# A change to a kernel

A Trainium2 kernel in raw Bass for eight cores. Each change is traced through the code before it is run; then its result is given, and at the end why.

## The inputs

The reference program's inputs, by name, type and shape, before any split over the cores:

~~~text
L0_attn_x: float32 [4, 1024, 256]
L0_attn_g_norm: float32 [256]
L0_attn_Wq: float32 [256, 2048]
L0_attn_Wkv: float32 [256, 256]
L0_attn_Wout: float32 [2048, 256]
L0_attn_g_out: float32 [256]
L0_ffn_w_gate: int8 [256, 1024]
L0_ffn_w_up: int8 [256, 1024]
L0_ffn_w_down: int8 [1024, 256]
L0_ffn_s_gate: float32 [1024]
L0_ffn_s_up: float32 [1024]
L0_ffn_s_down: float32 [256]
~~~

## The kernel

This version passes the check below. Parts that the changes do not touch are left out, as marked.

~~~python
import concourse.bass as bass
from concourse import mybir
from contextlib import ExitStack
CORES = 8
def bass_mqa_postln_swiglu_core(nc, x, g_norm, w_q, w_kv, w_out, g_out,
                                w_gate, w_up, w_down, s_gate, s_up, s_down, out):
    F32, F32R, I8 = mybir.dt.float32, mybir.dt.float32r, mybir.dt.int8
    ALU, ACT, AX = mybir.AluOpType, mybir.ActivationFunctionType, mybir.AxisListType
    w_gate, w_up, w_down = (w.bitcast(I8) for w in (w_gate, w_up, w_down))
    P = 128
    T, D = x.shape
    OWN = out.shape[0]
    DH = w_kv.shape[1] // 2
    H = w_q.shape[1] // DH
    INTER = w_gate.shape[1]
    assert DH == P and D == 2 * P and T == 2 * OWN
    C = D // P
    NT, HT = T // P, OWN // P
    W = 2 * OWN
    UH = NT // 2
    PAIRS = H // 2
    STEPS = 2 * UH
    UNITS = PAIRS * STEPS
    NB = 4
    AHEAD = 2
    KO = INTER // P
    NF = 4
    LAG = 4
    B = 32
    QUADS = P // B
    LN_EPS, L2_EPS, SCALE = 1e-5, 1e-12, 16.0
    Q_EPS = L2_EPS / (SCALE * SCALE)
    PASSES = ((0, 1), (1, 0), (0, 0))
    SPLIT = 3
    WHOLE = H - SPLIT
    ITEMS = WHOLE + 2 * SPLIT
    LAST = UNITS - SPLIT * UH
    FULL = UNITS - 4
    HQ = OWN // 2
    PT = HT // 2
    HALVES = 2
    AT_Q, AT_DEN_ODD, AT_Y_ODD, AT_DEN_EVEN, AT_Y_EVEN = 0, 1, 2, 3, 6
    AT_SCALE, AT_TURN, AT_MOVED, AT_QT = (2, 3), (3, 4), (4, 5), (5, 6)
    x_v = x.rearrange("(g p t) d -> g p t d", p=P, t=PT)
    wq_v = w_q.rearrange("(c p) (k n) -> k p c n", p=P, k=PAIRS)
    wo_v = w_out.rearrange("(k h p) d -> k p h d", p=P, h=2)
    out_v = out.rearrange("(g p t) d -> g t p d", p=P, t=PT)
    with ExitStack() as top:
        def sem(name):
            return top.enter_context(nc.semaphore(name))
        def sb(name, shape, dt, where=None):
            return (where or top).enter_context(nc.sbuf_tensor(name, shape, dt))
        ps_s = [top.enter_context(nc.psum_tensor(f"ps_s{i}", [P, W], F32)) for i in range(2)]
        ps_aux = top.enter_context(nc.psum_tensor("ps_aux", [P, W], F32))
        ps_out = top.enter_context(nc.psum_tensor("ps_out", [P, W], F32))
        ident = sb("ident", [P, P], F32)
        half_neg = sb("half_neg", [P, NT], F32)
        ln_eps, k_eps, q_eps = (sb(f"{n}_eps", [P, NT], F32) for n in ("ln", "k", "q"))
        silu_out = sb("silu_out", [P, 1], F32)
        stats = sb("stats", [P, NT, 6], F32)
        mv = sb("mv", [P, NT, 2], F32)
        var_eps = sb("var_eps", [P, NT], F32)
        rstd = sb("rstd", [P, NT], F32)
        sumsq = sb("sumsq", [P, NT], F32)
        sumsq_eps = sb("sumsq_eps", [P, NT], F32)
        rnorm = sb("rnorm", [P, NT], F32)
        k_sumsq = sb("k_sumsq", [P, NT], F32)
        k_sumsq_eps = sb("k_sumsq_eps", [P, NT], F32)
        k_rnorms = sb("k_rnorms", [P, NT], F32)
        g_col = sb("g_col", [P, C], F32)
        g_out_b = sb("g_out_b", [P, D], F32)
        wkv = [sb(f"wkv_{s}", [P, C, 2 * DH], F32R) for s in ("hi", "lo")]
        wq_raw = [sb(f"wq_raw{i}", [P, C, 2 * DH], F32) for i in range(2)]
        wq = [[sb(f"wq{i}_{s}", [P, C, 2 * DH], F32R) for s in ("hi", "lo")] for i in range(2)]
        wo_raw = [sb(f"wo_raw{i}", [P, 2, D], F32) for i in range(2)]
        wo = [[sb(f"wo{i}_{s}", [P, 2, D], F32R) for s in ("hi", "lo")] for i in range(2)]
        x_own = sb("x_own", [P, HT, D], F32)
        xnT = [sb(f"xnT_{s}", [P, C, T], F32R) for s in ("hi", "lo")]
        kT = [sb(f"kT_{s}", [P, T], F32R) for s in ("hi", "lo")]
        v = [sb(f"v_{s}", [P, NT, DH], F32R) for s in ("hi", "lo")]
        v32 = sb("v32", [P, NT, DH], F32)
        qT = [[sb(f"qT{i}_{s}", [P, 2, OWN], F32R) for s in ("hi", "lo")] for i in range(2)]
        sum_a, sum_b = sb("sum_a", [P, W], F32), sb("sum_b", [P, W], F32)
# ... lines 84 to 88 left out
        acc_y = sb("acc_y", [P, HT, D], F32)
        q_turns = sb("q_turns", [P, 2, OWN], F32)
        qT32 = sb("qT32", [P, 2, OWN], F32)
        q_kept = [nc.dram_tensor(f"q_kept{hd}", [P, OWN], F32).ap() for hd in range(2)]
        wi8 = [sb(f"wi8_{s}", [P, C, INTER], I8) for s in ("gate", "up")]
# ... lines 94 to 97 left out
        with ExitStack() as early:
            x_other = sb("x_other", [P, HT, D], F32, early)
            xhat = sb("xhat", [P, NT, D], F32, early)
            k32 = sb("k32", [P, NT, DH], F32, early)
            k_sq = sb("k_sq", [P, NT, DH], F32, early)
            warm = sb("warm", [P, OWN], F32R, early)
            wkv_raw = sb("wkv_raw", [P, C, 2 * DH], F32, early)
        wg = [sb(f"w_{s}", [P, C, INTER], F32R) for s in ("gate", "up")]
        wd = sb("w_down", [P, KO, D], F32R)
        with ExitStack() as attn:
            p_hi = [sb(f"p_hi{i}", [P, W], F32R, attn) for i in range(NB)]
            p_lo = [sb(f"p_lo{i}", [P, W], F32R, attn) for i in range(NB)]
            q32, q_sq = sb("q32", [P, W], F32, attn), sb("q_sq", [P, W], F32, attn)
            p32 = [sb(f"p32_{i}", [P, W], F32, attn) for i in range(NB)]
        x2 = sb("x2", [P, HT, D], F32)
# ... lines 113 to 124 left out
        xt_mm, xt_hi, xt_lo = map(sem, ("xt_mm", "xt_hi", "xt_lo"))
        kv_mm, k_squared, v_hi, v_lo, v_joined, k_sum, k_eps_added, k_rnorm, k_normed = map(
            sem, ("kv_mm", "k_squared", "v_hi", "v_lo", "v_joined", "k_sum", "k_eps_added", "k_rnorm", "k_normed"))
        kt_mm, kt_hi, kt_lo = map(sem, ("kt_mm", "kt_hi", "kt_lo"))
        q_mm, q_squared, q_copied, q_sum, q_eps_added, q_rnorm, q_normed = map(
            sem, ("q_mm", "q_squared", "q_copied", "q_sum", "q_eps_added", "q_rnorm", "q_normed"))
        qt_mm, qt_hi, qt_lo = map(sem, ("qt_mm", "qt_hi", "qt_lo"))
        q_scaled, q_turned = map(sem, ("q_scaled", "q_turned"))
        qt_moved = [sem(f"qt_moved{hd}") for hd in range(2)]
        qt_kept = [sem(f"qt_kept{hd}") for hd in range(2)]
        MOVED = 16
        s_mm, p_done, p_lo_done, pv_mm = map(sem, ("s_mm", "p_done", "p_lo_done", "pv_mm"))
# ... lines 137 to 148 left out
        CONSTS, F_DMAS, F_CASTS = 6, 6, 6
        AT_START, AT_X = 11, (2, 4)
        def item_of(n):
            if n < LAST:
                return n // UH, n % UH
            return WHOLE + (n - LAST) // 2, (n - LAST) % 2
        def columns(e):
            if e < WHOLE:
                return slice(0, OWN)
            g = (e - WHOLE) // SPLIT
            return slice(g * HQ, (g + 1) * HQ)
        def head(e):
            return e if e < WHOLE else WHOLE + (e - WHOLE) % SPLIT
        def tiles(e):
            return range(columns(e).start // P, columns(e).stop // P)
        def bank(e):
            c = columns(e)
            return slice((e % 2) * OWN + c.start, (e % 2) * OWN + c.stop)
        def units_done(e):
            return UH * (e + 1) if e < WHOLE else LAST + 2 * (e - WHOLE + 1)
        def den_ps(e):
            start = 0 if e < WHOLE else OWN
            return ps_aux[:, start:start + P * len(tiles(e))].rearrange("p (t n) -> p t n", n=P)
        def y_ps(e):
            return ps_aux if e < ITEMS - 1 else ps_out
        def half(i):
            return slice(i * HT, (i + 1) * HT)
        def keys(i):
            return slice(i * OWN, (i + 1) * OWN)
        def x_tiles(g):
            return (x_own, x_other)[g // 2][:, (g % 2) * PT:(g % 2 + 1) * PT, :]
        def x_cols(g):
            return slice(g * HQ, (g + 1) * HQ)
        def xt_ps(g):
            return (ps_s[0], ps_aux)[g // 2][:, (g % 2) * OWN:(g % 2 + 1) * OWN].rearrange("p (c t) -> p c t", c=C)
        def q_step(k, hd=1):
            return hd + 1 if k == 0 else k + 2
        def q_sums(of, k, hd):
            return of[:, :] if k else of[:, :].rearrange("p (t h) -> p h t", h=2)[:, hd]
        def by_pe(k):
            return k in (0, PAIRS - 1)
        def pe_turns(k, hd):
            return hd + 1 if k == 0 else 2 + hd + 1
        def dma_turns(k):
            return k if k < PAIRS - 1 else PAIRS - 2
        def q_blocks(hd):
            return q32[:, :].rearrange("p (t h j b) -> p h j t b", h=2, t=HT, b=B)[:, hd]
        def turned(hd):
            return q_turns[:, hd, :].rearrange("p (j t b) -> p j t b", j=QUADS, t=HT)
        def moved(hd):
            return qT32[:, hd, :].rearrange("p (i t b) -> p t i b", i=QUADS, t=HT)
        def by_tile(of):
            return of.rearrange("p (t i b) -> p t i b", t=HT, i=QUADS)
        def q_units(of, k, hd):
            return (of[:, :].rearrange("p (n d) -> p n d", d=DH) if k else
                    of[:, :].rearrange("p (t h d) -> p h t d", h=2, d=DH)[:, hd])
        def down_out(t):
            return (ps_out, ps_aux)[t // PT][:, (t % PT) * OWN:(t % PT) * OWN + D]
        def x2t_ps(g):
            return (ps_s[1], ps_aux)[g][:, OWN:W].rearrange("p (c t) -> p c t", c=C)
        def gate_up_ps(u, m):
            start = (u % 2) * OWN + m * HQ
            return ps_s[(u // 2) % 2][:, start:start + HQ]
        def chunk(u):
            return divmod(u, KO)
        block = top.enter_context(nc.Block())
        @block.sync
        def _(sp):
            for g in range(2):
                sp.dma_start(x_tiles(g), x_v[g]).then_inc(x_loaded[g], 16)
            sp.dma_start(wq_raw[0][:, :, :], wq_v[0]).then_inc(wq_loaded[0], 16)
            sp.dma_start(wkv_raw[:, :, :], w_kv.rearrange("(c p) n -> p c n", p=P)).then_inc(wkv_loaded, 16)
            sp.wait_ge(x_loaded[1], 16)
            for g in range(2, NT // PT):
                sp.dma_start(x_tiles(g), x_v[g]).then_inc(x_loaded[g], 16)
            sp.wait_ge(wkv_loaded, 16)
            sp.dma_start(wq_raw[1][:, :, :], wq_v[1]).then_inc(wq_loaded[1], 16)
            for k in range(2):
                sp.dma_start(wo_raw[k][:, :, :], wo_v[k]).then_inc(wo_loaded[k], 16)
            sp.dma_start(wi8[0][:, :, :], w_gate.rearrange("(c p) n -> p c n", p=P)).then_inc(f_loaded, 16)
            sp.dma_start(wi8[1][:, :, :], w_up.rearrange("(c p) n -> p c n", p=P)).then_inc(f_loaded, 16)
            sp.dma_start(wd8[:, :, :], w_down.rearrange("(k p) n -> p k n", p=P)).then_inc(f_loaded, 16)
            sp.dma_start(sg_col[:, :], s_gate.rearrange("(k p) -> p k", p=P), allow_slow_non_contiguous=True).then_inc(f_loaded, 16)
            sp.dma_start(su_col[:, :], s_up.rearrange("(k p) -> p k", p=P), allow_slow_non_contiguous=True).then_inc(f_loaded, 16)
            sp.dma_start(sd_b[:, :], s_down.rearrange("(a d) -> a d", a=1).partition_broadcast(P)).then_inc(f_loaded, 16)
            sp.dma_start(g_out_b[:, :], g_out.rearrange("(a d) -> a d", a=1).partition_broadcast(P)).then_inc(g_out_loaded, 16)
            def wq_load(k):
                sp.wait_ge(wq_lo, k - 1)
                sp.dma_start(wq_raw[k % 2][:, :, :], wq_v[k]).then_inc(wq_loaded[k % 2], 16)
            def wo_load(k):
                sp.wait_ge(wo_lo, k - 1)
                sp.dma_start(wo_raw[k % 2][:, :, :], wo_v[k]).then_inc(wo_loaded[k % 2], 16)
            def q_move(k, hd):
                sp.wait_ge(q_turned, 2 * (k - 1) + hd + 1)
                if k >= 2:
                    sp.wait_ge(qt_lo, 2 * (k - 1) + hd + 1)
                for i in range(QUADS):
                    sp.dma_start(q_kept[hd].rearrange("(j a) (i n) -> i a j n", a=B, i=QUADS)[i],
                                 q_turns[i * B:(i + 1) * B, hd, :].rearrange("a (j n) -> a j n", j=QUADS)).then_inc(qt_kept[hd], 16)
                sp.wait_ge(qt_kept[hd], 16 * QUADS * k)
                sp.dma_start(qT32[:, hd, :], q_kept[hd]).then_inc(qt_moved[hd], 16)
            wq_load(2)
            wo_load(2)
            wq_load(3)
            for k in range(PAIRS - 2):
                for hd in range(2):
                    q_move(k + 1, hd)
                if k + 3 < PAIRS:
                    wo_load(k + 3)
                if k + 4 < PAIRS:
                    wq_load(k + 4)
            for t in range(HT):
                sp.wait_ge(y_done, t + 1)
                sp.dma_start(out_v[t // PT, t % PT], y[:, t, :]).then_inc(y_stored, 16)
            sp.wait_ge(y_stored, 16 * HT)
        @block.gpsimd
        def _(pool):
            nc.gpsimd.memset(ident[:, :], 0.0).then_inc(const_ready, 1)
            nc.gpsimd.memset(half_neg[:, :], -0.5).then_inc(const_ready, 1)
            for to, eps in ((ln_eps, LN_EPS), (k_eps, L2_EPS), (q_eps, Q_EPS)):
                nc.gpsimd.memset(to[:, :], eps).then_inc(const_ready, 1)
            pool.wait_ge(const_ready, CONSTS - 1)
            nc.gpsimd.affine_select(out=ident[:, :], in_=ident[:, :], compare_op=ALU.not_equal, fill=1.0,
                                    base=0, pattern=[[-1, P]], channel_multiplier=1).then_inc(const_ready, 1)
            def rsqrt(to, eps_to, of, eps, cols, ready, added, done, value):
                n = cols.stop - cols.start
                pool.wait_ge(ready, value)
                nc.gpsimd.tensor_tensor(eps_to[:, cols], of, eps[:, 0:n], ALU.add).then_inc(added, 1)
                pool.wait_ge(added, value)
                nc.gpsimd.tensor_tensor(to[:, cols], eps_to[:, cols], half_neg[:, 0:n], ALU.pow).then_inc(done, 1)
            def x_rstds(g):
                tiles_g = slice(g * PT, (g + 1) * PT)
                rsqrt(rstd, var_eps, mv[:, tiles_g, 1], ln_eps, tiles_g, x_mv, x_eps, x_rstd, g + 1)
            def k_rsqrt(i):
                rsqrt(k_rnorms, k_sumsq_eps, k_sumsq[:, half(i)], k_eps, half(i), k_sum, k_eps_added, k_rnorm, i + 1)
            def q_rsqrt(k, hd=1):
                pool.wait_ge(q_sum, q_step(k, hd))
                n = NT if k else HT
                nc.gpsimd.tensor_tensor(q_sums(sumsq_eps, k, hd), q_sums(sumsq, k, hd), q_eps[:, 0:n], ALU.add).then_inc(q_eps_added, 1)
                pool.wait_ge(q_eps_added, q_step(k, hd))
                nc.gpsimd.tensor_tensor(q_sums(rnorm, k, hd), q_sums(sumsq_eps, k, hd), half_neg[:, 0:n], ALU.pow).then_inc(q_rnorm, 1)
            def wq_split(k):
                pool.wait_ge(wq_hi, k + 1)
                nc.gpsimd.tensor_tensor(wq[k % 2][1][:, :, :], wq_raw[k % 2][:, :, :], wq[k % 2][0][:, :, :], ALU.subtract).then_inc(wq_lo, 1)
# ... lines 293 to 304 left out
            def row_rstds(g, i):
                cols = slice(g * PT, (g + 1) * PT)
                rsqrt(rstd, var_eps, mv[:, cols, 1], ln_eps, cols, post_mv, post_eps, post_rstd, 2 * g + i + 1)
# ... lines 308 to 313 left out
        def _(act):
            def wq_split(k):
                act.wait_ge(wq_loaded[k % 2], 16 * (k // 2 + 1))
                if k >= 2:
                    act.wait_ge(q_mm, k - 1)
                act.activation(wq[k % 2][0][:, :, :], wq_raw[k % 2][:, :, :], ACT.Copy).then_inc(wq_hi, 1)
            def wo_split(k):
                act.wait_ge(wo_loaded[k % 2], 16 * (k // 2 + 1))
                if k >= 2:
                    act.wait_ge(y_mm, 2 * (k - 1))
                act.activation(wo[k % 2][0][:, :, :], wo_raw[k % 2][:, :, :], ACT.Copy).then_inc(wo_hi, 1)
            def cast(i):
                if i < 4:
                    to, of = wg[i // 2][:, i % 2, :], wi8[i // 2][:, i % 2, :]
                else:
                    to, of = (w[:, (i - 4) * (KO // 2):(i - 3) * (KO // 2), :] for w in (wd, wd8))
                act.activation(to, of, ACT.Copy).then_inc(f_cast, 1)
            def x_evac(g):
                act.wait_ge(xt_mm, g + 1)
                for c in range(C):
                    ins = act.activation(xnT[0][:, c, x_cols(g)], xt_ps(g)[:, c, :], ACT.Copy, scale=g_col[:, c:c + 1])
                ins.then_inc(xt_hi, 1)
            def kv_evac(i, ps):
                act.wait_ge(kv_mm, i + 1)
                kv = ps[:, :].rearrange("p (t n) -> p t n", n=2 * DH)
                act.activation(k_sq[:, half(i), :], kv[:, :, 0:DH], ACT.Square).then_inc(k_squared, 1)
                act.activation(v[0][:, half(i), :], kv[:, :, DH:2 * DH], ACT.Copy).then_inc(v_hi, 1)
            def kt_evac(i, ps):
                act.wait_ge(kt_mm, i + 1)
                act.activation(kT[0][:, keys(i)], ps, ACT.Copy).then_inc(kt_hi, 1)
            def q_evac(k, ps):
                act.wait_ge(q_mm, k + 1)
                if k >= 2:
                    act.wait_ge(q_turned, 2 * (k - 1))
                for hd in range(1 if k else 2):
                    act.activation(q_units(q_sq, k, hd), q_units(ps, k, hd), ACT.Square).then_inc(q_squared, 1)
                act.activation(q32[:, :], ps[:, :], ACT.Copy).then_inc(q_copied, 1)
            def q_scale(k, hd):
                act.wait_ge(q_rnorm, q_step(k))
                for t in range(HT):
                    u = 2 * t + hd
                    ins = act.activation(q32[:, u * DH:(u + 1) * DH], q32[:, u * DH:(u + 1) * DH], ACT.Copy, scale=rnorm[:, u:u + 1])
                ins.then_inc(q_scaled, 1)
            def qt_moved_evac(k, hd):
                act.wait_ge(qt_moved[hd], MOVED * dma_turns(k))
                act.activation(by_tile(qT[k % 2][0][:, hd, :]), moved(hd), ACT.Copy).then_inc(qt_hi, 1)
            def qt_evac(k, hd, ps):
                act.wait_ge(qt_mm, pe_turns(k, hd))
                act.activation(qT[k % 2][0][:, hd, :], ps, ACT.Copy).then_inc(qt_hi, 1)
            def exps(n):
                act.wait_ge(s_mm, n + 1)
                if n >= NB:
                    act.wait_ge(pv_mm, n + 1 - NB)
                    e, j = item_of(n - NB)
                    if e < WHOLE:
                        act.wait_ge(a_done, 3 * e + max(j, 1))
                    else:
                        act.wait_ge(half_done, e - WHOLE + 1)
                if n >= FULL:
                    act.activation(p32[n % NB][:, :], ps_s[n % 2][:, :], ACT.Exp, scale=SCALE).then_inc(p_done, 1)
                    return
                act.activation(p32[n % NB][:, :], ps_s[n % 2][:, :], ACT.Exp, scale=SCALE)
                act.activation(p_hi[n % NB][:, :], ps_s[n % 2][:, :], ACT.Exp, scale=SCALE).then_inc(p_done, 1)
            def out_split(e):
                act.wait_ge(pv_mm, units_done(e))
                if e >= 2:
                    act.wait_ge(y_mm, e - 1)
                act.activation(oT[e % 2][0][:, columns(e)], ps_out[:, bank(e)], ACT.Copy).then_inc(ot_hi, 1)
            act.dma_start(g_col[:, :], g_norm.rearrange("(c p) -> p c", p=P), allow_slow_non_contiguous=True).then_inc(g_loaded, 16)
            wq_split(0)
            act.wait_ge(g_loaded, 16)
            x_evac(0)
            act.wait_ge(wkv_loaded, 16)
            act.activation(wkv[0][:, :, :], wkv_raw[:, :, :], ACT.Copy).then_inc(wkv_hi, 1)
            x_evac(1)
            q_evac(0, ps_s[1])
            x_evac(2)
            kv_evac(0, ps_out)
            qt_evac(0, 0, ps_s[0][:, 0:OWN])
            x_evac(3)
            wq_split(1)
            kt_evac(0, ps_s[1][:, 0:OWN])
            qt_evac(0, 1, ps_s[1][:, OWN:W])
            kv_evac(1, ps_aux)
            exps(0)
            kt_evac(1, ps_out[:, OWN:W])
            exps(1)
            wo_split(0)
            for k in range(PAIRS - 2):
                for s in range(STEPS):
                    n = STEPS * k + s + AHEAD
                    if s == 0 and k >= 1:
                        out_split(2 * k - 1)
                    if s == 0 and k + 2 < PAIRS:
                        wq_split(k + 2)
                    if s == UH:
                        out_split(2 * k)
                    if s == AT_Q:
                        q_evac(k + 1, ps_aux)
                    exps(n)
                    if s in AT_SCALE:
                        q_scale(k + 1, AT_SCALE.index(s))
                    if s in AT_MOVED:
                        qt_moved_evac(k + 1, AT_MOVED.index(s))
                    if s == 5:
                        wo_split(k + 1)
                    if k == 1 and s == 1:
                        act.wait_ge(f_loaded, 16 * F_DMAS)
                    if k >= 1 and s in (1, 7) and 2 * (k - 1) + s // 6 < F_CASTS:
                        cast(2 * (k - 1) + s // 6)
            k, n = PAIRS - 2, LAST - UH
            out_split(2 * k - 1)
            q_evac(k + 1, ps_aux)
            exps(n + 2)
            exps(n + 3)
            exps(LAST)
            for hd in range(2):
                qt_evac(k + 1, hd, ps_aux[:, hd * OWN:(hd + 1) * OWN])
            exps(LAST + 1)
            out_split(2 * k)
            exps(LAST + 2)
            exps(LAST + 3)
            wo_split(k + 1)
            for e in range(WHOLE, ITEMS - 2):
                out_split(e)
                for i in range(2):
                    exps(LAST + 2 * (e - WHOLE) + 4 + i)
            act.activation(silu_out[:, :], half_neg[:, 0:1], ACT.Silu)
            out_split(ITEMS - 2)
            def x2_evac(g):
                act.wait_ge(x2t_mm, g + 1)
                act.activation(x2T[0][:, :, g * HQ:(g + 1) * HQ], x2t_ps(g), ACT.Copy).then_inc(x2t_hi, 1)
            def hidden_hi(u):
                g, o = chunk(u)
                act.wait_ge(h_done, u + 1)
                act.activation(h[0][:, o, g * HQ:(g + 1) * HQ], h32[u % NF][:, :], ACT.Copy).then_inc(h_hi, 1)
            x2_evac(0)
            out_split(ITEMS - 1)
            for u in range(HALVES * KO):
                if u == KO:
                    x2_evac(1)
# ... lines 455 to 461 left out
            hidden_hi(HALVES * KO - 1)
        @block.vector
        def _(dve):
            def x_norm(g):
                dve.wait_ge(x_loaded[g], 16)
                for t in range(PT):
                    ins = nc.vector.bn_stats(stats[:, g * PT + t, :], x_tiles(g)[:, t, :])
                ins.then_inc(x_stats, 1)
                dve.wait_ge(x_stats, g + 1)
                for t in range(g * PT, (g + 1) * PT):
                    ins = nc.vector.bn_aggr(mv[:, t, :], stats[:, t, :])
                ins.then_inc(x_mv, 1)
            def x_apply(g):
                dve.wait_ge(x_rstd, g + 1)
                for t in range(PT):
                    n = g * PT + t
                    ins = nc.vector.tensor_scalar(xhat[:, n, :], x_tiles(g)[:, t, :], mv[:, n, 0:1], rstd[:, n:n + 1],
                                                  ALU.subtract, ALU.mult)
                ins.then_inc(x_hat, 1)
            def x_split(g):
                dve.wait_ge(xt_hi, g + 1)
                for c in range(C):
                    ins = nc.vector.scalar_tensor_tensor(out=xnT[1][:, c, x_cols(g)], in0=xt_ps(g)[:, c, :],
                                                         scalar=g_col[:, c:c + 1], in1=xnT[0][:, c, x_cols(g)],
                                                         op0=ALU.mult, op1=ALU.subtract)
                ins.then_inc(xt_lo, 1)
            def k_norm_sum(i):
                dve.wait_ge(k_squared, i + 1)
                nc.vector.tensor_reduce(k_sumsq[:, half(i)], k_sq[:, half(i), :], AX.X, ALU.add).then_inc(k_sum, 1)
            def k_norm(i, ps):
                dve.wait_ge(k_rnorm, i + 1)
                dve.wait_ge(v_hi, i + 1)
                kv = ps[:, :].rearrange("p (t n) -> p t n", n=2 * DH)
                nc.vector.tensor_tensor(k32[:, half(i), :], kv[:, :, 0:DH],
                                        k_rnorms[:, half(i)].unsqueeze(2).broadcast_to((P, HT, DH)), ALU.mult).then_inc(k_normed, 1)
            def v_split(i, ps):
                dve.wait_ge(v_hi, i + 1)
                kv = ps[:, :].rearrange("p (t n) -> p t n", n=2 * DH)
                nc.vector.tensor_tensor(v[1][:, half(i), :], kv[:, :, DH:2 * DH], v[0][:, half(i), :], ALU.subtract).then_inc(v_lo, 1)
            def v_join():
                dve.wait_ge(v_lo, 2)
                nc.vector.tensor_tensor(v32[:, :, :], v[0][:, :, :], v[1][:, :, :], ALU.add).then_inc(v_joined, 1)
            def kt_split(i, ps):
                dve.wait_ge(kt_hi, i + 1)
                nc.vector.tensor_tensor(kT[1][:, keys(i)], ps, kT[0][:, keys(i)], ALU.subtract).then_inc(kt_lo, 1)
            def q_norm_sum(k, hd=1):
                dve.wait_ge(q_squared, q_step(k, hd))
                if k >= 1:
                    dve.wait_ge(q_rnorm, q_step(k - 1))
                nc.vector.tensor_reduce(q_sums(sumsq, k, hd), q_units(q_sq, k, hd), AX.X, ALU.add).then_inc(q_sum, 1)
            def q_turn(k, hd):
                dve.wait_ge(q_scaled, 2 * (k - 1) + hd + 1)
                if k >= 2:
                    dve.wait_ge(qt_moved[hd], MOVED * (k - 1))
                nc.vector.transpose(turned(hd), q_blocks(hd)).then_inc(q_turned, 1)
            def qt_moved_split(k, hd):
                dve.wait_ge(qt_hi, 2 * k + hd + 1)
                nc.vector.tensor_tensor(by_tile(qT[k % 2][1][:, hd, :]), moved(hd), by_tile(qT[k % 2][0][:, hd, :]), ALU.subtract).then_inc(qt_lo, 1)
            def q_norm(k, hd=1):
                dve.wait_ge(q_rnorm, q_step(k, hd))
                dve.wait_ge(q_copied, k + 1)
                n = NT if k else HT
                nc.vector.tensor_tensor(q_units(q32, k, hd), q_units(q32, k, hd),
                                        q_sums(rnorm, k, hd).unsqueeze(2).broadcast_to((P, n, DH)), ALU.mult).then_inc(q_normed, 1)
            def qt_split(k, hd, ps):
                dve.wait_ge(qt_hi, 2 * k + hd + 1)
                nc.vector.tensor_tensor(qT[k % 2][1][:, hd, :], ps, qT[k % 2][0][:, hd, :], ALU.subtract).then_inc(qt_lo, 1)
            def p_split(n):
                dve.wait_ge(p_done, n + 1)
                if n >= NB:
                    dve.wait_ge(pv_mm, n + 1 - NB)
                nc.vector.tensor_tensor(p_lo[n % NB][:, :], p32[n % NB][:, :], p_hi[n % NB][:, :], ALU.subtract).then_inc(p_lo_done, 1)
            def sum_first_units(e):
                if e >= 1:
                    dve.wait_ge(p_summed, e)
                nc.vector.tensor_tensor(sum_a[:, :], p32[0][:, :], p32[1][:, :], ALU.add).then_inc(a_done, 1)
            def sum_unit(e, j):
                dve.wait_ge(a_done, 3 * e + j - 1)
                nc.vector.tensor_tensor(sum_a[:, :], sum_a[:, :], p32[j][:, :], ALU.add).then_inc(a_done, 1)
            def sum_fold(e):
                dve.wait_ge(a_done, 3 * e + 3)
                if e >= 2:
                    dve.wait_ge(den_mm, e - 1)
                nc.vector.tensor_tensor(p_sum[e % 2][:, :], sum_a[:, 0:OWN], sum_a[:, OWN:W], ALU.add).then_inc(p_summed, 1)
            def wq_split(k):
                dve.wait_ge(wq_hi, k + 1)
                nc.vector.tensor_tensor(wq[k % 2][1][:, :, :], wq_raw[k % 2][:, :, :], wq[k % 2][0][:, :, :], ALU.subtract).then_inc(wq_lo, 1)
            def wo_split(k):
                dve.wait_ge(wo_hi, k + 1)
                nc.vector.tensor_tensor(wo[k % 2][1][:, :, :], wo_raw[k % 2][:, :, :], wo[k % 2][0][:, :, :], ALU.subtract).then_inc(wo_lo, 1)
            def den_inverse(e):
                dve.wait_ge(den_mm, e + 1)
                ts = tiles(e)
                nc.vector.tensor_reduce(den[:, e % 2, ts.start:ts.stop], den_ps(e), AX.X, ALU.add).then_inc(den_sum, 1)
                dve.wait_ge(den_sum, e + 1)
                nc.vector.reciprocal(rden[:, e % 2, ts.start:ts.stop], den[:, e % 2, ts.start:ts.stop]).then_inc(den_inv, 1)
            def out_split(e):
                dve.wait_ge(ot_hi, e + 1)
                nc.vector.tensor_tensor(oT[e % 2][1][:, columns(e)], ps_out[:, bank(e)], oT[e % 2][0][:, columns(e)], ALU.subtract).then_inc(ot_lo, 1)
            def y_tile(e, t):
                first = (t - tiles(e).start) * D
                ps, r = y_ps(e)[:, first:first + D], rden[:, e % 2, t:t + 1]
                if e == 0:
                    return nc.vector.tensor_scalar(acc_y[:, t, :], ps, r, None, ALU.mult)
                return nc.vector.scalar_tensor_tensor(out=acc_y[:, t, :], in0=ps, scalar=r, in1=acc_y[:, t, :], op0=ALU.mult, op1=ALU.add)
            def y_add(e):
                dve.wait_ge(y_mm, e + 1)
                dve.wait_ge(den_inv, e + 1)
                if e >= 1:
                    dve.wait_ge(y_added, e)
                for t in tiles(e):
                    ins = y_tile(e, t)
                ins.then_inc(y_added, 1)
# ... lines 575 to 590 left out
            q_norm_sum(0, 1)
            q_norm(0, 0)
            x_split(2)
            k_norm_sum(0)
            qt_split(0, 0, ps_s[0][:, 0:OWN])
            q_norm(0, 1)
            k_norm(0, ps_out)
            x_split(3)
            kt_split(0, ps_s[1][:, 0:OWN])
            v_split(0, ps_out)
            qt_split(0, 1, ps_s[1][:, OWN:W])
            k_norm_sum(1)
            k_norm(1, ps_aux)
            v_split(1, ps_aux)
            p_split(0)
            kt_split(1, ps_out[:, OWN:W])
            p_split(1)
            sum_first_units(0)
            wo_split(0)
            for k in range(PAIRS - 2):
                for s in range(STEPS):
                    n = STEPS * k + s + AHEAD
                    if s == 0:
                        if k >= 1:
                            out_split(2 * k - 1)
                        q_norm_sum(k + 1)
                    if s == 1 and k >= 1:
                        den_inverse(2 * k - 1)
                    if s == 2 and k >= 1:
                        y_add(2 * k - 1)
                    if s == UH:
                        out_split(2 * k)
                    if s in AT_TURN:
                        q_turn(k + 1, AT_TURN.index(s))
                    if s in AT_QT:
                        qt_moved_split(k + 1, AT_QT.index(s))
                    if s == AT_DEN_EVEN:
                        den_inverse(2 * k)
                    if s == AT_Y_EVEN:
                        y_add(2 * k)
                    p_split(n)
                    if s == 0:
                        sum_unit(2 * k, 2)
                    if s == 1:
                        sum_unit(2 * k, 3)
                        sum_fold(2 * k)
                    if s == UH - 1:
                        sum_first_units(2 * k + 1)
                    if s == UH:
                        sum_unit(2 * k + 1, 2)
                    if s == UH + 1:
                        sum_unit(2 * k + 1, 3)
                        sum_fold(2 * k + 1)
                        if k + 2 < PAIRS:
                            wq_split(k + 2)
                    if s == UH + 2:
                        wo_split(k + 1)
                        if k == 0:
                            v_join()
                    if s == STEPS - 1 and k + 2 < PAIRS:
                        sum_first_units(2 * k + 2)
            steps = 0
            def rows_step(g, after, one):
                nonlocal steps
                if after:
                    dve.wait_ge(post_step, after)
                for t in range(g * PT, (g + 1) * PT):
                    ins = one(t)
                ins.then_inc(post_step, 1)
                steps += 1
                return steps
            def rows_stats(g, after):
                return rows_step(g, after, lambda t: nc.vector.bn_stats(stats[:, t, :], acc_y[:, t, :]))
            def rows_moments(g, after):
                dve.wait_ge(post_step, after)
                for t in range(g * PT, (g + 1) * PT):
                    ins = nc.vector.bn_aggr(mv[:, t, :], stats[:, t, :])
                ins.then_inc(post_mv, 1)
            def rows_centre(g):
                dve.wait_ge(post_mv, 2 * g + 1)
                dve.wait_ge(g_out_loaded, 16)
                return rows_step(g, 0, lambda t: nc.vector.scalar_tensor_tensor(
                    out=acc_y[:, t, :], in0=acc_y[:, t, :], scalar=mv[:, t, 0:1], in1=g_out_b[:, :], op0=ALU.subtract, op1=ALU.mult))
            def rows_residual(g, after):
                dve.wait_ge(post_rstd, 2 * g + 1)
                return rows_step(g, after, lambda t: nc.vector.scalar_tensor_tensor(
                    out=acc_y[:, t, :], in0=acc_y[:, t, :], scalar=rstd[:, t:t + 1], in1=x_own[:, t, :], op0=ALU.mult, op1=ALU.add))
            def rows_norm(g):
                dve.wait_ge(post_rstd, 2 * g + 2)
                for t in range(g * PT, (g + 1) * PT):
                    ins = nc.vector.tensor_scalar(x2[:, t, :], acc_y[:, t, :], mv[:, t, 0:1], rstd[:, t:t + 1], ALU.subtract, ALU.mult)
                ins.then_inc(x2_done, 1)
            def x2_split(g):
                dve.wait_ge(x2t_hi, g + 1)
                to = slice(g * HQ, (g + 1) * HQ)
                nc.vector.tensor_tensor(x2T[1][:, :, to], x2t_ps(g), x2T[0][:, :, to], ALU.subtract).then_inc(x2t_lo, 1)
            def sum_half(e):
                i = e - WHOLE
                dve.wait_ge(p_done, units_done(e))
                if i:
                    dve.wait_ge(half_folded, i)
                first = NB * (i % 2) // 2
                nc.vector.tensor_tensor(sum_b[:, :], p32[first][:, :], p32[first + 1][:, :], ALU.add).then_inc(half_done, 1)
            def fold_half(e):
                i = e - WHOLE
                dve.wait_ge(half_done, i + 1)
                dve.wait_ge(p_summed, e)
                nc.vector.tensor_tensor(fold_b[:, :], sum_b[:, 0:OWN], sum_b[:, OWN:W], ALU.add).then_inc(half_folded, 1)
                dve.wait_ge(half_folded, i + 1)
                dve.wait_ge(den_mm, e - 1)
                nc.vector.tensor_tensor(p_sum[e % 2][:, 0:HQ], fold_b[:, 0:HQ], fold_b[:, HQ:OWN], ALU.add).then_inc(p_summed, 1)
# ... lines 702 to 761 left out
            def hidden(u):
                dve.wait_ge(silu_done, u + 1)
                if u >= NF:
                    dve.wait_ge(h_lo[u - NF], 1)
                nc.vector.scalar_tensor_tensor(out=h32[u % NF][:, :], in0=gate_up_ps(u, 1), scalar=su_col[:, u % KO:u % KO + 1],
                                               in1=silu[u % NF][:, :], op0=ALU.mult, op1=ALU.mult).then_inc(h_done, 1)
            def hidden_lo(u):
                g, o = chunk(u)
                dve.wait_ge(h_hi, u + 1)
                to = slice(g * HQ, (g + 1) * HQ)
                nc.vector.tensor_tensor(h[1][:, o, to], h32[u % NF][:, :], h[0][:, o, to], ALU.subtract).then_inc(h_lo[u], 1)
# ... lines 773 to 798 left out
            def y_scale(t):
                dve.wait_ge(down_mm, t + 1)
                nc.vector.tensor_tensor(y[:, t, :], down_out(t), sd_b[:, :], ALU.mult).then_inc(y_scaled, 1)
            def y_residual(t):
                dve.wait_ge(y_scaled, t + 1)
                nc.vector.tensor_tensor(y[:, t, :], y[:, t, :], x2[:, t, :], ALU.add).then_inc(y_sum, 1)
            def y_moments(t):
                dve.wait_ge(y_sum, t + 1)
                nc.vector.bn_stats(stats[:, t, :], y[:, t, :]).then_inc(y_stats[t], 1)
                dve.wait_ge(y_stats[t], 1)
                nc.vector.bn_aggr(mv[:, t, :], stats[:, t, :]).then_inc(y_mv, 1)
            def y_norm(t):
                dve.wait_ge(y_rstd, t + 1)
                nc.vector.tensor_scalar(y[:, t, :], y[:, t, :], mv[:, t, 0:1], rstd[:, t:t + 1], ALU.subtract, ALU.mult).then_inc(y_done, 1)
            for u in range(KO, 2 * KO):
                hidden(u)
# ... lines 815 to 836 left out
        def _(pe):
            def x_transpose(g):
                pe.wait_ge(x_hat, g + 1)
                for t in range(PT):
                    for c in range(C):
                        ins = pe.transpose(xt_ps(g)[:, c, t * P:(t + 1) * P], xhat[:, g * PT + t, c * P:(c + 1) * P], ident[:, :])
                ins.then_inc(xt_mm, 1)
            def kv_project(i, ps, ts):
                pe.wait_ge(wkv_lo, 1)
                for t in ts:
                    if t % PT == 0:
                        pe.wait_ge(xt_lo, (i * HT + t) // PT + 1)
                    for c in range(C):
                        for m, (a, w) in enumerate(PASSES):
                            ins = pe.matmul(ps[:, t * 2 * DH:(t + 1) * 2 * DH], xnT[a][:, c, (i * HT + t) * P:(i * HT + t + 1) * P],
                                            wkv[w][:, c, :], start=(c == 0 and m == 0), stop=(c == C - 1 and m == 2))
                if ts.stop == HT:
                    ins.then_inc(kv_mm, 1)
            def k_transpose(i, ps):
                pe.wait_ge(k_normed, i + 1)
                for t in range(HT):
                    ins = pe.transpose(ps[:, t * P:(t + 1) * P], k32[:, i * HT + t, :], ident[:, :])
                ins.then_inc(kt_mm, 1)
            def q_project(k, ps):
                pe.wait_ge(wq_lo, k + 1)
                for t in range(HT):
                    if k == 0 and t % PT == 0:
                        pe.wait_ge(xt_lo, t // PT + 1)
                    for c in range(C):
                        for m, (a, w) in enumerate(PASSES):
                            ins = pe.matmul(ps[:, t * 2 * DH:(t + 1) * 2 * DH], xnT[a][:, c, t * P:(t + 1) * P],
                                            wq[k % 2][w][:, c, :], start=(c == 0 and m == 0), stop=(c == C - 1 and m == 2))
                ins.then_inc(q_mm, 1)
            def q_transpose(k, hd, ps):
                pe.wait_ge(q_normed, hd + 1 if k == 0 else 3)
                for t in range(HT):
                    ins = pe.transpose(ps[:, t * P:(t + 1) * P], q32[:, (2 * t + hd) * DH:(2 * t + hd + 1) * DH], ident[:, :])
                ins.then_inc(qt_mm, 1)
            def scores(n):
                k, hd = divmod(head(item_of(n)[0]), 2)
                if n < LAST and n % UH == 0:
                    pe.wait_ge(qt_lo, n // UH + 1)
                if LAST <= n < LAST + 2 * SPLIT and n % 2 == 0:
                    pe.wait_ge(qt_lo, head(item_of(n)[0]) + 1)
                if n == 0:
# ... lines 882 to 893 left out
            def second(n):
                (e, i), q = item_of(n), bank(item_of(n)[0])
                per = W // len(tiles(e)) // P
                if n < FULL:
                    pe.wait_ge(p_lo_done, n + 1)
                else:
                    pe.wait_ge(p_done, n + 1)
                if n == FULL:
                    pe.wait_ge(v_joined, 1)
                if n in (0, UH // 2):
                    pe.wait_ge(v_lo, 1 if n == 0 else 2)
                if i == 0 and e >= 2:
                    pe.wait_ge(ot_lo, e - 1)
                for j in range(per):
# ... lines 908 to 912 left out
                    for m, (a, w) in enumerate(((1, 0), (0, 0), (0, 1))):
                        ins = pe.matmul(ps_out[:, q], v[a][:, t, :], (p_hi, p_lo)[w][n % NB][:, j * (W // per):(j + 1) * (W // per)],
                                        start=(t == 0 and m == 0), stop=(t == NT - 1 and m == 2))
                ins.then_inc(pv_mm, 1)
            def denominators(e):
                pe.wait_ge(p_summed, e + 1)
                for i in range(len(tiles(e))):
                    ins = pe.transpose(den_ps(e)[:, i], p_sum[e % 2][:, i * P:(i + 1) * P], ident[:, :])
                ins.then_inc(den_mm, 1)
            def project(e):
                pe.wait_ge(ot_lo, e + 1)
                k, hd = divmod(head(e), 2)
                pe.wait_ge(wo_lo, k + 1)
                if e < ITEMS - 1:
                    pe.wait_ge(den_inv, e + 1)
                for i, t in enumerate(tiles(e)):
                    for m, (a, w) in enumerate(PASSES):
                        ins = pe.matmul(y_ps(e)[:, i * D:(i + 1) * D], oT[e % 2][a][:, t * P:(t + 1) * P],
                                        wo[k % 2][w][:, hd, :], start=(m == 0), stop=(m == 2))
                ins.then_inc(y_mm, 1)
            def warm_up(count, ps, of):
                for n in range(count):
                    pe.matmul(ps, of[:, 0:P], of[:, 0:OWN], start=True, stop=True)
            pe.wait_ge(warm_ready, 1)
            warm_up(AT_START, ps_out[:, 0:OWN], warm)
# ... lines 938 to 956 left out
            for k in range(PAIRS - 2):
                for s in range(STEPS):
                    n = STEPS * k + s
                    if s == AT_Q:
                        if k >= 1:
                            pe.wait_ge(y_added, 2 * k - 1)
                        else:
                            pe.wait_ge(k_normed, 2)
                            pe.wait_ge(v_lo, 2)
                        q_project(k + 1, ps_aux)
                    scores(n + AHEAD)
                    if s == AT_DEN_ODD and k >= 1:
                        pe.wait_ge(q_copied, k + 2)
                        denominators(2 * k - 1)
                    if s == AT_Y_ODD and k >= 1:
                        project(2 * k - 1)
                    if s == AT_DEN_EVEN:
                        if k >= 1:
                            pe.wait_ge(y_added, 2 * k)
                        else:
                            pe.wait_ge(q_copied, k + 2)
                        denominators(2 * k)
                    if s == AT_Y_EVEN:
# ... lines 980 to 982 left out
            def x2_transpose(g):
                pe.wait_ge(x2_done, g + 1)
                for c in range(C):
                    for t in range(PT):
                        ins = pe.transpose(x2t_ps(g)[:, c, t * P:(t + 1) * P], x2[:, g * PT + t, c * P:(c + 1) * P], ident[:, :])
                ins.then_inc(x2t_mm, 1)
            def gate_up(u):
                g, o = chunk(u)
                if o == 0:
                    pe.wait_ge(x2t_lo, g + 1)
                if u >= NF:
                    pe.wait_ge(h_done, u - NF + 1)
                for m in range(2):
                    for c in range(C):
                        for a in (1, 0):
                            ins = pe.matmul(gate_up_ps(u, m), wg[m][:, c, o * P:(o + 1) * P], x2T[a][:, c, g * HQ:(g + 1) * HQ],
                                            start=(c == 0 and a == 1), stop=(c == C - 1 and a == 0))
                ins.then_inc(gu_mm, 1)
            def down(u):
                g, o = chunk(u)
                pe.wait_ge(h_lo[u], 1)
                if u == 0:
                    pe.wait_ge(y_added, ITEMS)
                for t in range(g * PT, (g + 1) * PT):
                    for a in (1, 0):
                        ins = pe.matmul(down_out(t), h[a][:, o, t * P:(t + 1) * P], wd[:, o, :],
                                        start=(o == 0 and a == 1), stop=(o == KO - 1 and a == 0))
                    if o == KO - 1:
                        ins.then_inc(down_mm, 1)
# ... lines 1012 to 1016 left out
            scores(n + 3)
            pe.wait_ge(q_copied, k + 2)
            denominators(2 * k - 1)
            second(n + 1)
# ... lines 1021 to 1069 left out
            second(LAST + 11)
            pe.wait_ge(f_cast, F_CASTS)
            for u in range(HALVES * KO):
                if u == KO:
# ... lines 1074 to 1087 left out
_INS = ['L0_attn_x', 'L0_attn_g_norm', 'L0_attn_Wq', 'L0_attn_Wkv', 'L0_attn_Wout', 'L0_attn_g_out', 'L0_ffn_w_gate',
        'L0_ffn_w_up', 'L0_ffn_w_down', 'L0_ffn_s_gate', 'L0_ffn_s_up', 'L0_ffn_s_down']
def kernel(**inputs):
# ... lines 1091 to 1095 left out
    for name in _INS[1:]:
        a = _np.ascontiguousarray(inputs[name])
        shared[f"in_{name}_dram"] = a.view(_np.int32) if a.dtype == _np.int8 else a
    x = _np.asarray(inputs['L0_attn_x'])
    batches, tokens, width = x.shape
# ... lines 1101 to 1103 left out
    for core in range(CORES):
# ... lines 1105 to 1109 left out
    for name in _INS:
        a = in_maps[0][f"in_{name}_dram"]
        args.append(nc.dram_tensor(f"in_{name}_dram", a.shape, _mybir.dt.from_np(a.dtype), kind="ExternalInput").ap())
    args.append(nc.dram_tensor("out_dram", (own, width), _mybir.dt.float32, kind="ExternalOutput").ap())
# ... lines 1114 to 1118 left out
~~~

## The check

Each version is built for the chip and then run in the instruction-level simulator with its race detector on. The run must end, and the outputs must be finite and agree with the reference within bounds. A version can fail by a data race, a semaphore race, a deadlock, NaN or inf, wrong values, a read of memory that it has not written, or a refusal by the build. The simulator fills memory that was never written with NaN and refuses most reads of bytes that still belong to an earlier tile. The race detector takes semaphore waits and drains, with what follows from them, as order. Queue order serves between TensorE's matmuls and transposes, except in the row-tile case below; on another engine it does not order a compute instruction's write after an earlier compute instruction's read, whatever the distance. It also counts as data races, when nothing orders them, two engines on one PSUM bank and 32-partition quadrant, reads included; two matmuls from different row tiles of one tiling mode into one bank and quadrant; and two Pool instructions in which different Q7 cores both read or both write the same 16 partitions, the cores being counted from each operand's start partition. A wait on an engine's compute instruction covers its earlier compute instructions. Most reads of SBUF or PSUM bytes last written under another tensor's name are refused, padding included.

## Change 1, to the kernel above

~~~diff
--- before.py
+++ after.py
@@ -40,7 +40,7 @@
     PT = HT // 2
     HALVES = 2
     AT_Q, AT_DEN_ODD, AT_Y_ODD, AT_DEN_EVEN, AT_Y_EVEN = 0, 1, 2, 3, 6
-    AT_SCALE, AT_TURN, AT_MOVED, AT_QT = (2, 3), (3, 4), (4, 5), (5, 6)
+    AT_SCALE, AT_TURN, AT_MOVED, AT_QT = (1, 2), (2, 3), (4, 6), (5, 7)
     x_v = x.rearrange("(g p t) d -> g p t d", p=P, t=PT)
     wq_v = w_q.rearrange("(c p) (k n) -> k p c n", p=P, k=PAIRS)
     wo_v = w_out.rearrange("(k h p) d -> k p h d", p=P, h=2)
@@ -242,11 +242,10 @@
                 sp.wait_ge(q_turned, 2 * (k - 1) + hd + 1)
                 if k >= 2:
                     sp.wait_ge(qt_lo, 2 * (k - 1) + hd + 1)
-                for i in range(QUADS):
-                    sp.dma_start(q_kept[hd].rearrange("(j a) (i n) -> i a j n", a=B, i=QUADS)[i],
-                                 q_turns[i * B:(i + 1) * B, hd, :].rearrange("a (j n) -> a j n", j=QUADS)).then_inc(qt_kept[hd], 16)
-                sp.wait_ge(qt_kept[hd], 16 * QUADS * k)
-                sp.dma_start(qT32[:, hd, :], q_kept[hd]).then_inc(qt_moved[hd], 16)
+                sp.dma_start(q_kept[hd], q_turns[:, hd, :]).then_inc(qt_kept[hd], 16)
+                sp.wait_ge(qt_kept[hd], 16 * k)
+                sp.dma_start(qT32[:, hd, :].rearrange("m (i n) -> m i n", i=QUADS),
+                             q_kept[hd].rearrange("(i a) (j n) -> (a j) i n", a=B, j=QUADS)).then_inc(qt_moved[hd], 16)
             wq_load(2)
             wo_load(2)
             wq_load(3)
@@ -347,7 +346,11 @@
                     act.wait_ge(q_turned, 2 * (k - 1))
                 for hd in range(1 if k else 2):
                     act.activation(q_units(q_sq, k, hd), q_units(ps, k, hd), ACT.Square).then_inc(q_squared, 1)
-                act.activation(q32[:, :], ps[:, :], ACT.Copy).then_inc(q_copied, 1)
+                if by_pe(k):
+                    act.activation(q32[:, :].rearrange("p (u a j) -> p u j a", a=B, j=QUADS),
+                                   ps[:, :].rearrange("p (u j a) -> p u j a", a=B, j=QUADS), ACT.Copy).then_inc(q_copied, 1)
+                else:
+                    act.activation(q32[:, :], ps[:, :], ACT.Copy).then_inc(q_copied, 1)
             def q_scale(k, hd):
                 act.wait_ge(q_rnorm, q_step(k))
                 for t in range(HT):
@@ -410,16 +413,18 @@
                         out_split(2 * k)
                     if s == AT_Q:
                         q_evac(k + 1, ps_aux)
+                    if s == AT_MOVED[0]:
+                        qt_moved_evac(k + 1, 0)
                     exps(n)
                     if s in AT_SCALE:
                         q_scale(k + 1, AT_SCALE.index(s))
-                    if s in AT_MOVED:
-                        qt_moved_evac(k + 1, AT_MOVED.index(s))
+                    if s == AT_MOVED[1]:
+                        qt_moved_evac(k + 1, 1)
                     if s == 5:
                         wo_split(k + 1)
                     if k == 1 and s == 1:
                         act.wait_ge(f_loaded, 16 * F_DMAS)
-                    if k >= 1 and s in (1, 7) and 2 * (k - 1) + s // 6 < F_CASTS:
+                    if k >= 1 and s in (3, 7) and 2 * (k - 1) + s // 6 < F_CASTS:
                         cast(2 * (k - 1) + s // 6)
             k, n = PAIRS - 2, LAST - UH
             out_split(2 * k - 1)
@@ -491,9 +496,9 @@
             def k_norm(i, ps):
                 dve.wait_ge(k_rnorm, i + 1)
                 dve.wait_ge(v_hi, i + 1)
-                kv = ps[:, :].rearrange("p (t n) -> p t n", n=2 * DH)
-                nc.vector.tensor_tensor(k32[:, half(i), :], kv[:, :, 0:DH],
-                                        k_rnorms[:, half(i)].unsqueeze(2).broadcast_to((P, HT, DH)), ALU.mult).then_inc(k_normed, 1)
+                k = ps[:, :].rearrange("p (t s j a) -> p t s j a", s=2, j=QUADS, a=B)[:, :, 0]
+                nc.vector.tensor_tensor(k32[:, half(i), :].rearrange("p t (a j) -> p t j a", j=QUADS), k,
+                                        k_rnorms[:, half(i)].unsqueeze(2).unsqueeze(3).broadcast_to((P, HT, QUADS, B)), ALU.mult).then_inc(k_normed, 1)
             def v_split(i, ps):
                 dve.wait_ge(v_hi, i + 1)
                 kv = ps[:, :].rearrange("p (t n) -> p t n", n=2 * DH)
@@ -620,8 +625,6 @@
                         y_add(2 * k - 1)
                     if s == UH:
                         out_split(2 * k)
-                    if s in AT_TURN:
-                        q_turn(k + 1, AT_TURN.index(s))
                     if s in AT_QT:
                         qt_moved_split(k + 1, AT_QT.index(s))
                     if s == AT_DEN_EVEN:
@@ -629,6 +632,8 @@
                     if s == AT_Y_EVEN:
                         y_add(2 * k)
                     p_split(n)
+                    if s in AT_TURN:
+                        q_turn(k + 1, AT_TURN.index(s))
                     if s == 0:
                         sum_unit(2 * k, 2)
                     if s == 1:
~~~

### Trace

1. The diff, hunk by hunk.
- Hunk 1: `AT_SCALE`, `AT_TURN`, `AT_MOVED`, `AT_QT` become (1,2), (2,3), (4,6), (5,7).
- Hunk 2: `q_move` writes `q_kept[hd]` with one DMA, waits `qt_kept[hd]` at 16·k, and loads `qT32` through a permuted DRAM view.
- Hunk 3: `q_evac` permutes `q32` columns within a head when `by_pe(k)`.
- Hunk 4: ScalarE runs the first `qt_moved_evac` before `exps(n)` at s=4, the second after it at s=6; a cast moves from s=1 to s=3.
- Hunk 5: `k_norm` writes `k32` permuted.
- Hunks 6 and 7: `q_turn` moves behind `p_split(n)`.

2. Sizes. Four `[P, W]` fp32 PSUM tensors fit the 16 KiB partition if W=1024, so OWN=512, HT=4, NT=8, UH=4, STEPS=8, DH=128. PAIRS is H // 2 = 8. No buffer grows.

3. Does the new head order agree between q and k? After `q_turn`, partition 32i+a, column 128j+n of `q_turns` holds dimension d=32j+a of tokens in quadrant i. The first DMA copies this straight. The second takes `"(i a) (j n) -> (a j) i n"`, so row 4a+j of `qT32` holds d=32j+a, column block i, inner n=(t,b). `moved(hd)` reads `(i t b)`, which fits. `k32` position 4a+j receives `k` at 32j+a. The `by_pe` copy puts PSUM column 32j+a at 4a+j. All three use one permutation, and the dot product is unchanged. `q_sq` and `k_sq` stay natural, but their sums do not depend on order. Check: d=33 is j=1, a=1, row 5 in each. Values agree.

4. Are the views legal? In the DRAM view, j has step 128 and count 4, and a has step 512 = 4·128. They merge into step 128, count 128; i has step 32·512; n has step 1. The SBUF side keeps 128 partitions in dim 0 and splits only the free columns. The ScalarE copy has three free dims [8,4,32] on both sides. `k_norm` has [4,4,32] on all three operands, with rnorm steps 1,0,0, and the same dim count as `by_tile`. It has one PSUM input. Nothing illegal shows.

5. The DMA counts. `q_move(1,0)` raises `qt_kept[0]` to 16 and waits 16; `q_move(2,0)` raises it to 32 and waits 32. One DMA per call, so the count matches. `qt_moved[hd]` gets 16 per call, and `MOVED = 16`. Could the second write of `q_kept` overtake the previous load? For k=2, hd=0 the line `sp.wait_ge(qt_lo, 2 * (k - 1) + hd + 1)` waits 3, the split of pair 1 hd 0, which follows `qt_hi` and `qt_moved`. That closes `q_kept` and `qT32`. `q_turns` is guarded by `dve.wait_ge(qt_moved[hd], MOVED * (k - 1))`: the load was issued only after the first DMA had landed.

6. Does the new schedule deadlock? PE first needs pair k+1 hd 0 at s=6, since n+AHEAD=8k+8, with `qt_lo` ≥ 2(k+1)+1. DVE gives this at s=5, after ScalarE's s=4 evacuation, after the DMA, after `q_turn` at DVE s=2, which needs `p_done` from ScalarE s=2 and `q_scaled` from s=1. No loop. Hd 1 is evacuated at ScalarE s=6, split at DVE s=7, and needed at PE s=2 of the next trip. No loop either. SP reaches `q_move(k+1,0)` past `wo_load(k+2)` and `wq_load(k+3)`, whose waits are met in trip k−1.

7. Casts. The wait on `f_loaded` is still at k=1, s=1, and the first cast is at s=3. `3 // 6` is 0, so cast numbers stay. `f_cast` counts are unchanged by this hunk.

8. `q_scale(k+1,0)` now runs at ScalarE s=1. It reads and writes `q32`, which `act.activation(q32[:, :], ps[:, :], ACT.Copy).then_inc(q_copied, 1)` wrote at s=0 on the same engine. What orders the read after the Copy? Its own wait is `act.wait_ge(q_rnorm, q_step(k))`. That comes from Pool, which waits `q_sum`, from DVE `q_norm_sum`, which waits `q_squared`. `q_squared` is raised by the Square, issued before the Copy. The Square's completion covers only instructions ahead of it, not the Copy.

9. Is there another chain? In trip k=1, s=1, n=11: `exps(11)` waits `s_mm` 12, `pv_mm` 8 and `a_done` 3·1+3=6. `pv_mm` 8 is `second(7)` and `a_done` 6 ends item 1; both belong to the previous trip. PE does wait `q_copied` at s=1, but after `scores(n + AHEAD)`, so `s_mm` 12 does not follow from it. The guard on reusing `ps_s` inside `scores` is left out; reuse by unit 11 requires only unit 9's exps, issued before this `q_evac`. In trip k=0, s=1, `exps(3)` requires only `s_mm` 4, and the PE wait on `q_copied` comes at s=3. The last k trip has the same form.

10. How was the earlier placement ordered? At s=2 with k≥1, `exps(8k+4)` waits for scores issued after the PE wait `pe.wait_ge(q_copied, k + 2)` at s=1. That chain covers the Copy, and still covers hd 1, now at s=2. At k=0 only the left-out guard in `scores` could supply it. Moving hd 0 to s=1 drops the chain.

11. Does queue order close it? Four exp ACTIVATEs lie between, so on time the Copy would be finished. The Trainium skill's page VectorE: DVE Perf Modes reports a same-engine read-after-write, a ScalarE accumulator case included, that goes stale without a semaphore, though one intervening op removed it in its DVE measurement. The check takes waits and drains as order, and between compute instructions of one engine grants queue order only to TensorE's matmuls and transposes, except in the row-tile case. Around this, even distant same-engine reads carry waits, such as `dve.wait_ge(y_added, e)` and `dve.wait_ge(a_done, 3 * e + j - 1)`. This stays open as an unordered read and rewrite of `q32`. Some doubt remains, because distance may be credited for a read after a write.

12. Remaining places. `q_turn` reads `q32` after `q_scaled`. The next `q_evac` waits `q_turned`. `qT[(k+1)%2]` is rewritten at s=4 after `exps(8k+5)`, whose `s_mm` wait covers pair k−1's scores. These close.

13. Weighing. Values, counts and progress hold. The riskiest access is the in-place scale of `q32` at s=1, whose only wait descends from the Square and not from the Copy. The forecast is a data race on `q32`, present from trip k=0 on every schedule if the detector demands a wait. Otherwise a pass would be expected.

Verdict before the run: it fails with a data race (chance of passing: 42 in 100).

### Result

The version failed with a data race.

~~~text
RaceCondition: Single-core race (core 0)
READ(q32) without proper synchronization with prior op WRITE(q32) which is Activation instruction #31, but this READ is only synchronized with Activation instructions through #30.
Prior Instruction I-320 : ACT Activation out=[dt.float32@q32_set:[[1024, 128], [1, 1024]]] in=[dt.float32@ps_aux_set:[[1024, 128], [1, 1024]], 0, 1, 0] func=ActivationFunctionType.Copy  update:S[q_copied]++1
Current Instruction I-328 : ACT Activation wait:S[q_rnorm]>=3 out=[dt.float32@q32_set:[[1024, 128], [1, 128]]] in=[dt.float32@q32_set:[[1024, 128], [1, 128]], 0, dt.float32@rnorm_set:[[8, 128], [1, 1]], 0] func=ActivationFunctionType.Copy 
~~~

## Trying a fix

Steps 8 to 10 found this fault. I-328 is `q_scale(1, 0)`, waiting `q_rnorm` >= 3; ACT #31 is the `q_copied` Copy, I-320, and the wait reaches only #30, the Square. A wait on `q_copied` in `q_scale` serves both heads and keeps the new `AT_SCALE`.

~~~diff
--- before.py
+++ after.py
@@ -354,4 +354,5 @@
             def q_scale(k, hd):
                 act.wait_ge(q_rnorm, q_step(k))
+                act.wait_ge(q_copied, k + 1)
                 for t in range(HT):
                     u = 2 * t + hd
~~~

The Copies of pairs 0 to k raise `q_copied` k + 1 times, so the wait names pair k's Copy: 2 for I-328. That Copy stands earlier in ScalarE's queue and needs nothing behind it, so no deadlock arises. The next increment comes after the wait in program order, so the count is safe. The remaining risk is a second fault in the new DMA views or the later evacuations, hidden by this one; the recounted waits close there, so a pass is expected. Chance of passing: 89 in 100.

The patched version passed the check.

The run confirms that a wait on `q_copied` closes the reported race and that no second fault stood behind it in this check; the patched version was not run on a chip. The patch cures the fault: it adds a real order and keeps the whole change, the early `AT_SCALE` included. For head 1 of pairs from 2 on it repeats an order that step 10 found already there. No hunk was tested alone.

## Why change 1 failed

The check decides it: on ScalarE only waits and drains, with what follows from them, count as order, and queue order does not. A wait on a compute instruction covers the engine's earlier compute instructions, never the next.

Before the change, for k >= 1, the scores issued behind PE's wait on `q_copied` ordered `exps` at s=2, and the scale after it. At k=0 the left-out part of `scores` likely did the same, by waiting for `exps(2)`, issued after the Copy.

On a chip harm is unlikely (not run). ScalarE's queue is strict FIFO, four 1024-column ACTIVATEs lie between, and back-to-back ones overlap by about 93 ns by the skill page on ScalarE. The measured stale reads were of consecutive instructions.

The trace in hindsight. The forecast was right, by the real cause. Step 8 decided it, and step 9 correctly excluded the `exps` waits at s=1.

Steps 9 and 10 leaned on the left-out guard in `scores`. The result confirms that it does not help at s=1, while the k=0 protection at s=2 stays an inference. Step 11's doubt is settled for the checker: four ACTIVATEs between earn no credit, even for a read after a write. The 1024 columns in the message confirm step 2's W. The patched version passed, which supports steps 3 to 7 on values, counts and progress.

To carry over. When a same-engine read of a buffer, on an engine other than TensorE, is moved earlier in a raw-semaphore schedule, trace its wait back to the exact instruction that wrote the buffer. A semaphore raised by the instruction just before that writer does not cover it, and the old slot may have been ordered only through another engine's wait.
